# A change to a kernel

A Trainium2 kernel in raw Bass. Each change is traced through the code before it is run; then its result is given, and at the end why.

## The inputs

The reference program's inputs, by name, type and shape:

~~~text
L0_attn_X: float32 [8, 512, 128]
L0_attn_W_in: float32 [128, 4096]
L0_attn_b_in: float32 [4096]
L0_attn_W_out: float32 [1024, 128]
L0_attn_b_out: float32 [128]
L0_ffn_Wr: float32 [48, 128]
L0_ffn_W1: float32 [48, 4, 128, 128]
L0_ffn_b1: float32 [48, 4, 128]
L0_ffn_W2: float32 [48, 4, 128, 32]
L0_ffn_b2: float32 [48, 4, 32]
L1_attn_ln_g: float32 [128]
L1_attn_ln_b: float32 [128]
L1_attn_Wq: float32 [128, 128]
L1_attn_bq: float32 [128]
L1_attn_Wk: float32 [128, 128]
L1_attn_bk: float32 [128]
L1_attn_Wv: float32 [128, 128]
L1_attn_bv: float32 [128]
L1_attn_Wp: float32 [128, 128]
L1_attn_Wo: float32 [128, 128]
L1_attn_bo: float32 [128]
L1_attn_u_bias: float32 [16, 8]
L1_attn_v_bias: float32 [16, 8]
L1_ffn_gate_w: float32 [128, 8]
L1_ffn_w0: float32 [128, 128]
L1_ffn_b0: float32 [128]
L1_ffn_w1: float32 [128, 128]
L1_ffn_b1: float32 [128]
~~~

## The kernel

This version passes the check below. Parts that the changes do not touch are left out, as marked.

~~~python
from collections import deque
from contextlib import ExitStack
import numpy as np
import concourse.bass as bass
from concourse import mybir
ALU = mybir.AluOpType
ACT = mybir.ActivationFunctionType
F32 = mybir.dt.float32
U32 = mybir.dt.uint32
AX_X = mybir.AxisListType.X
P = 128
LN_EPS = 1e-5
POW_EPS = 1e-4
class Line:
    def __init__(self, name, new_sem, in_order=False):
        self.name, self.new_sem, self.in_order, self.last = name, new_sem, in_order, None
        self.queue, self.waited = [], {}
        self.stage("start")
    def stage(self, stage):
        self.sem, self.count = self.new_sem(f"{self.name}_{stage}"), 0
    def wait(self, *tickets):
        for t in tickets:
            if t is None:
                continue
            sem, value = t
            if self.waited.get(sem.name, 0) < value:
                self.waited[sem.name] = value
                self.queue.append(lambda e, s=sem, v=value: e.wait_ge(s, v))
    def do(self, emit, *needs, signal=True):
        self.wait(*needs, self.last if self.in_order else None)
        if not signal:
            self.queue.append(emit)
            return None
        self.count += 1
        sem = self.sem
        self.queue.append(lambda e: emit(e).then_inc(sem, 1))
        self.last = (sem, self.count)
        return self.last
    def dma(self, lane, out, in_, *needs):
        self.wait(*needs)
        lane.total += 16
        self.queue.append(lambda e: e.dma_start(out, in_).then_inc(lane.sem, 16))
        return (lane.sem, lane.total)
    def play(self, engine):
        for step in self.queue:
            step(engine)
class Lane:
    def __init__(self, sem):
        self.sem, self.total = sem, 0
class Machine:
    def __init__(self, nc, ctx):
        self.nc, self.ctx = nc, ctx
        self.pe = Line("pe", self.semaphore)
        self.act = Line("act", self.semaphore)
        self.dve = Line("dve", self.semaphore)
        self.pool = Line("pool", self.semaphore, in_order=True)
        self.sp = Line("sp", self.semaphore)
        self.stage_ctx = None
    def semaphore(self, name):
        return self.ctx.enter_context(self.nc.semaphore(name))
    def lane(self, name):
        return Lane(self.semaphore(name))
    def sb(self, name, shape, dt=F32):
        return self.ctx.enter_context(self.nc.sbuf_tensor(name, shape, dt))
    def stage_sb(self, name, shape, dt=F32):
        return self.stage_ctx.enter_context(self.nc.sbuf_tensor(name, shape, dt))
    def stage(self, name):
        for line in (self.pe, self.act, self.dve, self.pool, self.sp):
            line.stage(name)
    def close_stage(self):
        lines = (self.pe, self.act, self.dve, self.pool)
        last = [(line.sem, line.count) for line in lines if line.count]
        for line in lines + (self.sp,):
            line.wait(*[t for t in last if t[0] is not line.sem])
            line.wait(*[t for t in last if t[0] is line.sem])
    def matmul(self, out, lhsT, rhs, *needs, start=True, stop=True, signal=True):
        return self.pe.do(lambda e: e.matmul(out, lhsT, rhs, start=start, stop=stop), *needs, signal=signal)
    def transpose(self, out, in_, ident, *needs, signal=True):
        return self.pe.do(lambda e: e.transpose(out, in_, ident), *needs, signal=signal)
    def activate(self, out, in_, func, *needs, **kw):
        return self.act.do(lambda e: e.activation(out, in_, func, **kw), *needs)
    def load_table(self, name):
        self.act.do(lambda e: e.preload_act_table_set(name), signal=False)
    def scalar_op(self, line, out, in_, s1, s2, op0, op1, *needs):
        if op1 is None:
            return line.do(lambda e: e.tensor_scalar(out, in_, s1, None, op0), *needs)
        return line.do(lambda e: e.tensor_scalar(out, in_, s1, s2, op0, op1), *needs)
    def tensor_op(self, line, out, a, b, op, *needs):
        return line.do(lambda e: e.tensor_tensor(out, a, b, op), *needs)
    def copy(self, line, out, in_, *needs):
        return line.do(lambda e: e.tensor_copy(out, in_), *needs)
    def memset(self, line, out, value, *needs):
        return line.do(lambda e: e.memset(out, value), *needs)
def make_constants(m):
    k = m.k = {}
    k["ident"], k["ones"] = m.sb("ident", [P, P]), m.sb("ones", [P, P])
    k["eps"] = m.sb("eps_cols", [P, 4])
    a = m.memset(m.pool, k["ident"][:, :], 0.0)
    m.pool.wait(a)
    m.pool.do(lambda e: e.affine_select(out=k["ident"][:, :], in_=k["ident"][:, :], compare_op=ALU.not_equal,
                                        fill=1.0, base=0, pattern=[[-1, P]], channel_multiplier=1))
    m.memset(m.pool, k["ones"][:, :], 1.0)
    m.memset(m.pool, k["eps"][:, 0:1], POW_EPS)
    m.memset(m.pool, k["eps"][:, 1:2], LN_EPS)
    k["ready"] = m.memset(m.pool, k["eps"][:, 2:3], 0.0)
def row_moments(m, x, tmp, n, *needs):
    stats, mv = tmp[0:2]
    for i in range(n):
        t = m.dve.do(lambda e, i=i: e.bn_stats(stats[:, i, :], x[:, i, :]), *needs, *tmp[4])
    m.dve.wait(t)
    for i in range(n):
        t = m.dve.do(lambda e, i=i: e.bn_aggr(mv[:, i, :], stats[:, i, :]))
    return t
def inverse_deviation(m, tmp, n, t):
    _, mv, lg, rstd = tmp[0:4]
    t = m.activate(lg[:, 0:n], mv[:, 0:n, 1], ACT.Ln, t, m.k["ready"], bias=m.k["eps"][:, 1:2])
    return m.activate(rstd[:, 0:n], lg[:, 0:n], ACT.Exp, t, scale=-0.5, bias=m.k["eps"][:, 2:3])
def normalise_rows(m, x, out, tmp, n, t, *needs):
    mv, rstd = tmp[1], tmp[3]
    for i in range(n):
        r = m.scalar_op(m.dve, out[:, i, :], x[:, i, :], mv[:, i, 0:1], rstd[:, i:i + 1],
                        ALU.subtract, ALU.mult, t, *needs)
    tmp[4][:] = [r]
    return r
def ln_buffers(make, name, n):
    return (make(name + "_stats", [P, n, 6]), make(name + "_mv", [P, n, 2]),
            make(name + "_lg", [P, n]), make(name + "_rstd", [P, n]), [])
def distance_attention(m, d, x1):
    B, T, D = d["X"].shape
    H, E = 16, 64
    G = 4
    NG = H // G
    NT = T // P
    sb = m.stage_sb
    k = m.k
    W = sb("a_W_in", [P, 4, H, E])
# ... lines 137 to 143 left out
    X = sb("a_X", [P, 2, NT, D])
    XT = sb("a_XT", [P, T])
    QA = sb("a_QA", [E + 2, 2, G, T])
    KA = sb("a_KA", [E + 2, 2, G, T])
    GT = sb("a_GT", [P, 3, 2, T])
    V = sb("a_V", [P, 2, NT, G, E])
    SQ = sb("a_SQ", [P, 2, 2, T])
    sums_out = sb("a_sums_out", [P, T])
    S = sb("a_S", [P, 2, G, NT, T])
    W2 = sb("a_W2", [P, 2, T])
    WS = sb("a_WS", [P, G, T])
    RR = sb("a_RR", [P, 2, T])
    HT = sb("a_HT", [P, H // 2, T])
    tmp = ln_buffers(sb, "a_ln", NT)
# ... lines 158 to 180 left out
    src = prj_ps[0:E, 0, 0:4 * H].rearrange("p (q o c) -> p o q c", o=2, c=4)
# ... lines 182 to 197 left out
    def prj_bank():
        i = turn["prj"]
        turn["prj"] = 1 - i
        return i, prj_ps[:, i, :], prj_free[i]
    def load_x(b):
        if b < B and b > 0:
            t_x[b % 2] = m.sp.dma(l_x[b % 2], X[:, b % 2, :, :], d["X"][b].rearrange("(n p) d -> p n d", p=P),
                                  x_used.get(b - 2))
    def transpose_x(b):
        i, bank, free = prj_bank()
        for n in range(NT):
            t = m.transpose(bank[:, n * P:(n + 1) * P], X[:, b % 2, n, :], k["ident"][:, :], t_x[b % 2], free,
                            k["ready"], signal=n == NT - 1)
        xT_ready[b] = m.copy(m.dve, XT[:, :], bank, t, xT_used.get(b - 1))
        prj_free[i] = xT_ready[b]
# ... lines 213 to 216 left out
        for part in parts:
# ... lines 218 to 240 left out
        i, bank, free = prj_bank()
        for part in range(2):
# ... lines 243 to 247 left out
        for part, dst in ((0, QA), (1, KA)):
# ... lines 249 to 289 left out
    def weights(u, h):
        s = u % 2
        flat = S[:, s, h, :, :].rearrange("p n t -> p (n t)")
        t = m.activate(flat, flat, ACT.Ln, d2_done[u, h], k["ready"], bias=k["eps"][:, 0:1])
        w_done[u, h] = m.activate(flat, flat, ACT.Exp, t, scale=-2.0, bias=k["eps"][:, 2:3])
    def sum_tiles(u, h):
        s = u % 2
        m.tensor_op(m.pool, W2[:, :, :], S[:, s, h, 0:2, :], S[:, s, h, 2:4, :], ALU.add, w_done[u, h])
        ws_done[u, h] = m.tensor_op(m.pool, WS[:, h, :], W2[:, 0, :], W2[:, 1, :], ALU.add, ws_used[h])
# ... lines 299 to 302 left out
        rows = [slice(0, E), slice(E, P)]
# ... lines 304 to 317 left out
    def divide_pair(u, pr):
        v, c = to_divide[u, pr]
        a = m.activate(RR[:, pr, :], pv_ps[:, 1, :], ACT.Ln, c, rr_used[pr], bias=k["eps"][:, 0:1])
        pv_free[1] = a
        inverse[u, pr] = m.activate(RR[:, pr, :], RR[:, pr, :], ACT.Exp, a, scale=-1.0, bias=k["eps"][:, 2:3])
    def normalise_pair(u, pr):
        ht = HT[:, 2 * (u % NG) + pr, :]
        rr_used[pr] = ht_ready[0] = m.tensor_op(m.dve, ht, ht, RR[:, pr, :], ALU.mult, inverse[u, pr],
                                                to_divide[u, pr][0])
    to_divide, gate_ready, inverse = {}, {}, {}
    rr_used, ht_ready, ws_used, ws_done = [None, None], [None], [None] * G, {}
    def finish_batch(b):
        Y = X[:, b % 2]
        for n in range(NT):
            t_xb = m.tensor_op(m.pool, Y[:, n, :], Y[:, n, :], bo[:, :], ALU.add, t_b, t_x[b % 2], xT_ready[b])
        i, bank, free = prj_bank()
# ... lines 334 to 341 left out
    def normalise_batch(b):
        o = x1[:, b * NT:(b + 1) * NT, :]
        r = x_used[b] = normalise_rows(m, X[:, b % 2], o, tmp, NT, inverse_deviation(m, tmp, NT, moments[0]))
        load_x(b + 2)
        rows = slice(b * T, (b + 1) * T)
        m.sp.dma(out_lane[0], m.x1_dram[rows, :].rearrange("(n p) d -> p n d", p=P), o, r)
        m.sp.dma(out_lane[1], m.acc_dram[0][rows, :].rearrange("(n p) d -> p n d", p=P), o, r)
# ... lines 349 to 357 left out
        now, before, after = u < units, 0 < u <= units, u + 1 < units
# ... lines 359 to 400 left out
def route(m, d, x1):
    E, D = d["Wr"].shape
    T = x1.shape[1] * P
    C = int(1.5 * T / E)
    HALF = T // 2
    k, sb = m.k, m.stage_sb
    assert C == P
    x1T = sb("r_x1T", [P, T])
    Wr = sb("r_Wr", [E, D])
    WrT = sb("r_WrT", [P, 64])
    L = sb("r_L", [P, HALF])
# ... lines 412 to 418 left out
    pick = sb("r_pick", [P, E])
    rows, mx, ex, sm, rs = (sb("r_rows", [E, C]), sb("r_mx", [E, 1]), sb("r_ex", [E, C]), sb("r_sm", [E, 1]),
                            sb("r_rs", [E, 1]))
    ps = m.ps
    mirror = sb("r_mirror", [P, P])
    m.memset(m.pool, mirror[:, :], 0.0)
    t_mirror = m.pool.do(lambda e: e.affine_select(out=mirror[:, :], in_=mirror[:, :], compare_op=ALU.not_equal,
                                                   fill=1.0, base=1 - P, pattern=[[1, P]], channel_multiplier=1))
    lane = m.lane("r_l")
    t_in = m.sp.dma(lane, Wr[:, :], d["Wr"])
    z = m.memset(m.dve, WrT[:, :], 0.0)
    t = m.transpose(ps[0][:, 0, 0:E], Wr[:, :], k["ident"][0:E, 0:E], t_in)
    w = m.copy(m.dve, WrT[:, 0:E], ps[0][:, 0, 0:E], t, z)
    m.memset(m.dve, off[0:64, :], 0.0)
    t_off = m.memset(m.dve, off[64:P, :], float(HALF))
    x1T_ready, free = [], [w, None]
    for q in range(T // 512):
        bank = ps[0][:, q % 2, :]
        for n in range(4):
            t = m.transpose(bank[:, n * P:(n + 1) * P], x1[:, 4 * q + n, :], k["ident"][:, :], free[q % 2],
                            signal=n == 3)
        free[q % 2] = m.copy(m.dve, x1T[:, q * 512:(q + 1) * 512], bank, t)
        x1T_ready.append(free[q % 2])
    for c in range(HALF // 512):
        out = ps[1 + c // 2][:, c % 2, :]
        m.matmul(out[0:64, :], WrT[:, :], x1T[:, c * 512:(c + 1) * 512], w, x1T_ready[-1])
        t = m.matmul(out[64:P, :], WrT[:, :], x1T[:, HALF + c * 512:HALF + (c + 1) * 512])
        last = m.copy(m.dve, L[:, c * 512:(c + 1) * 512], out, t)
    for r in range(C // 8):
        eight = slice(8 * r, 8 * r + 8)
        t = m.dve.do(lambda e, s=eight: e.max(vals[:, s], L[:, :]), last)
        t = m.dve.do(lambda e, s=eight: e.max_index(idx[:, s], vals[:, s], L[:, :]), t)
        last = m.dve.do(lambda e, s=eight: e.match_replace(L[:, :], vals[:, s], L[:, :], -3.0e38), t)
    t = m.copy(m.dve, idxf[:, :], idx[:, :], last)
    t = m.scalar_op(m.dve, idxf[:, :], idxf[:, :], off[:, 0:1], None, ALU.add, None, t, t_off)
    m.transpose(ps[0][:, 0, 0:P], vals[:, :], k["ident"][:, :], t)
    t = m.transpose(ps[0][:, 0, P:2 * P], idxf[:, :], k["ident"][:, :])
    m.copy(m.dve, vT[:, :], ps[0][:, 0, 0:P], t)
    t = m.copy(m.dve, iT[:, :], ps[0][:, 0, P:2 * P])
    m.matmul(ps[3][:, 0, 0:E], mirror[:, :], vT[:, 64:64 + E], t, t_mirror)
    t = m.matmul(ps[3][:, 0, 64:64 + E], mirror[:, :], iT[:, 64:64 + E])
    m.copy(m.dve, vB[:, :], ps[3][:, 0, 0:E], t)
    t = m.copy(m.dve, iB[:, :], ps[3][:, 0, 64:64 + E])
    m.tensor_op(m.dve, ge[:, :], vT[:, 0:E], vB[:, :], ALU.is_ge, t)
    m.tensor_op(m.dve, best[:, :], vT[:, 0:E], vB[:, :], ALU.max)
    t = m.tensor_op(m.dve, dif[:, :], iT[:, 0:E], iB[:, :], ALU.subtract)
    t = m.tensor_op(m.dve, dif[:, :], dif[:, :], ge[:, :], ALU.mult, t)
    t = m.tensor_op(m.dve, pick[:, :], dif[:, :], iB[:, :], ALU.add, t)
    m.routed = m.copy(m.dve, m.token[:, :], pick[:, :], t)
    t = m.transpose(ps[0][0:E, 1, 0:C], best[:, :], k["ident"][:, :], m.routed)
    a = m.copy(m.dve, rows[:, :], ps[0][0:E, 1, 0:C], t)
    t = m.dve.do(lambda e: e.tensor_reduce(mx[:, :], rows[:, :], AX_X, ALU.max), a)
    t = m.scalar_op(m.dve, rows[:, :], rows[:, :], mx[:, 0:1], None, ALU.subtract, None, t)
    t = m.activate(ex[:, :], rows[:, :], ACT.Exp, t, bias=k["eps"][0:E, 2:3], accum_out=sm[:, 0:1])
    t = m.dve.do(lambda e: e.reciprocal(rs[:, :], sm[:, :]), t)
    t = m.scalar_op(m.dve, ex[:, :], ex[:, :], rs[:, 0:1], None, ALU.mult, None, t)
    t = m.transpose(ps[3][:, 1, 0:E], ex[:, :], k["ident"][0:E, 0:E], t)
    m.share_ready = m.copy(m.dve, m.share[:, :], ps[3][:, 1, 0:E], t)
NACC = 4
def experts(m, d):
    E, NS, D, M = d["W1"].shape
    K = d["W2"].shape[3]
    k, sb = m.k, m.stage_sb
    NB = 4
    xg = sb("e_xg", [P, NB, D])
    xgT = sb("e_xgT", [P, NB, P])
    W1 = sb("e_W1", [P, NB, NS, M])
    W2 = sb("e_W2", [P, NB, NS, K])
    b2 = sb("e_b2", [1, NB, NS * K])
    b1r = sb("e_b1r", [P, 2, M])
    b1T = sb("e_b1T", [P, E * NS])
    hT = sb("e_hT", [P, NB, NS, P])
    y = sb("e_y", [P, NACC, NS * K])
    l_b1 = m.lane("e_l_b1")
    l_w = [m.lane(f"e_l_w{i}") for i in range(NB)]
    l_g = [m.lane(f"e_l_g{i}") for i in range(NB)]
    l_s = [m.lane(f"e_l_s{i}") for i in range(NACC)]
    half = E * NS // 2
    t_b1 = m.sp.dma(l_b1, b1r[0:half, :, :], d["b1"].rearrange("e s m -> (e s) m").rearrange("(a r) m -> r a m", a=2))
    for a in range(2):
        t = m.transpose(m.ps[0][:, 0, a * half:(a + 1) * half], b1r[0:half, a, :], k["ident"][0:half, 0:half], t_b1)
    t_b1T = m.copy(m.dve, b1T[:, :], m.ps[0][:, 0, 0:E * NS], t)
    t_w, t_g = {}, {}
    xg_used, w_used, y_sent = {}, {}, {}
    def load(e):
        i = e % NB
        m.sp.wait(w_used.get(e - NB))
        m.sp.dma(l_w[i], W1[:, i, :, :], d["W1"][e].rearrange("s d m -> d s m"))
        m.sp.dma(l_w[i], W2[:, i, :, :], d["W2"][e].rearrange("s m k -> m s k"))
        t_w[e] = m.sp.dma(l_w[i], b2[:, i, :], d["b2"][e].rearrange("(a s) k -> a (s k)", a=1))
        m.pool.wait(m.routed, *m.x1_stored, xg_used.get(e - NB))
        lane = l_g[i]
        lane.total += 16
        m.pool.queue.append(lambda g, e=e, i=i, lane=lane: g.indirect_dma_start(
            xg[:, i, :], None, m.x1_dram[:, :], bass.IndirectOffsetOnAxis(m.token[:, e:e + 1], 0)).then_inc(lane.sem, 16))
        t_g[e] = (lane.sem, lane.total)
    evac = {}
    ps_free = {}
    def transpose_in(e):
        i = e % NB
        bank = m.ps[0][:, e % 2, 0:P]
        t = m.transpose(bank, xg[:, i, :], k["ident"][:, :], t_g[e], ps_free.get(("x", e % 2)), t_b1T)
        xg_used[e] = t
        v = m.copy(m.dve, xgT[:, i, :], bank, t, w_used.get(e - NB))
        ps_free["x", e % 2] = v
        evac[e] = v
    def hidden(e):
        i = e % NB
        bank = m.ps[1][:, e % 2, :]
        for s in range(NS):
            t = m.matmul(bank[:, s * P:(s + 1) * P], W1[:, i, s, :], xgT[:, i, :], t_w[e], evac[e],
                         ps_free.get(("h", e % 2)), signal=s == NS - 1)
        for s in range(NS):
            a = m.activate(hT[:, i, s, :], bank[:, s * P:(s + 1) * P], ACT.Gelu, t, t_b1T, w_used.get(e - NB),
                           bias=b1T[:, e * NS + s:e * NS + s + 1])
        ps_free["h", e % 2] = a
        return a
    def output(e, a):
        i, j = e % NB, e % NACC
        bank = m.ps[2][:, e % 2, 0:NS * K]
        t = m.matmul(bank, k["ones"][0:1, :], b2[:, i, :], t_w[e], ps_free.get(("y", e % 2)), start=True, stop=False,
                     signal=False)
        for s in range(NS):
            t = m.matmul(bank[:, s * K:(s + 1) * K], hT[:, i, s, :], W2[:, i, s, :], a, start=False, stop=s == NS - 1,
                         signal=s == NS - 1)
        w_used[e] = t
        v = m.scalar_op(m.dve, y[:, j, :], bank, m.share[:, e:e + 1], None, ALU.mult, None, t, m.share_ready,
                        y_sent.get(e - NACC))
        ps_free["y", e % 2] = v
        lane = l_s[j]
        m.pool.wait(v, y_sent.get(e - NACC), *m.x1_stored, m.zeroed)
        lane.total += 16
        m.pool.queue.append(lambda g, e=e, j=j, lane=lane: g.indirect_dma_start(
            m.acc_dram[j][:, :], bass.IndirectOffsetOnAxis(m.token[:, e:e + 1], 0), y[:, j, :], None,
            compute_op=ALU.add).then_inc(lane.sem, 16))
        y_sent[e] = (lane.sem, lane.total)
    act_done = {}
    for e in range(NB - 1):
        load(e)
    for e in range(E + 1):
        if e < E:
            transpose_in(e)
            act_done[e] = hidden(e)
        if e > 0:
            output(e - 1, act_done[e - 1])
        if e + NB - 1 < E:
            load(e + NB - 1)
    m.scattered = [y_sent[e] for e in range(E - NACC, E)]
class Joiner:
    def __init__(self, m, x2):
        self.m, self.x2 = m, x2
        sb = m.stage_sb
        self.A = sb("j_A", [P, 1, NACC, 4, P])
        self.tmp = ln_buffers(sb, "j_ln", 4)
        self.lane = m.lane("j_l")
        self.used, self.ready = None, {}
    def steps(self, b, x2_free=None):
        m, NT = self.m, 4
        a = self.A[:, 0]
        m.pool.wait(*m.scattered, self.used)
        for j in range(NACC):
            t = m.pool.dma(self.lane, a[:, j], m.acc_dram[j][b * NT * P:(b + 1) * NT * P, :]
                           .rearrange("(n p) d -> p n d", p=P))
        yield
        u = m.tensor_op(m.dve, a[:, 0], a[:, 0], a[:, 1], ALU.add, t)
        v = m.tensor_op(m.dve, a[:, 2], a[:, 2], a[:, 3], ALU.add)
        t = m.tensor_op(m.dve, a[:, 0], a[:, 0], a[:, 2], ALU.add, u, v)
        t = row_moments(m, a[:, 0], self.tmp, NT, t)
        yield
        t = inverse_deviation(m, self.tmp, NT, t)
        self.used = self.ready[b] = normalise_rows(m, a[:, 0], self.x2[:, b % 3], self.tmp, NT, t, x2_free)
        yield
def relative_attention(m, d, dffn, out):
    B, T, D, H = 8, 512, 128, 16
    DH = D // H
    NT = T // P
    HB = H // 2
    SCALE = float(DH) ** -0.5
    LEFT = [(0, 0, 3), (1, 3, 2), (2, 5, 1)]
    RIGHT = [(0, 0), (1, 1), (2, 2), (0, 3), (1, 4), (0, 5)]
    ROWS = 6 * DH
    BF16 = mybir.dt.bfloat16
    k, sb = m.k, m.stage_sb
    x2 = sb("c_x2", [P, 3, NT, D])
    joiner = Joiner(m, x2)
    ffn = GatedLayers(m, dffn, out)
    Wq, Wk, Wp, Wv, Wo = (sb("c_" + n, [P, D]) for n in ("Wq", "Wk", "Wp", "Wv", "Wo"))
    rows = sb("c_rows", [1, 6, D])
    cols = sb("c_cols", [P, 6])
    bv, bo = sb("c_bv", [P, D]), sb("c_bo", [P, D])
    peT = sb("c_peT", [P, T])
    XN = sb("c_XN", [P, NT, D])
    XNT = sb("c_XNT", [P, T])
    PART = sb("c_PART", [P, 3, 3, T], BF16)
    RES = sb("c_RES", [P, 2, T])
    QU = sb("c_QU", [P, 2, HB, T], BF16)
    QV = sb("c_QV", [P, 2, HB, T], BF16)
    KR = sb("c_KR", [P, 2, HB // 2, T], BF16)
    PR = sb("c_PR", [P, H // 2, T], BF16)
    V = sb("c_V", [P, 2, NT, H, 32])
    fold = sb("c_fold", [P, DH + 1])
    NU, NK = 2, 3
    U = sb("c_U", [P, NU, NT, T + 1])
    SK = sb("c_SK", [P, NK, NT, T])
    TS = sb("c_TS", [P, 2, NT, T])
    MX = sb("c_MX", [P, 2, NT])
    EX = sb("c_EX", [P, 2, NT, T])
    OT = sb("c_OT", [P, T])
    RS = sb("c_RS", [P, NT])
    HD = sb("c_HD", [P, NT, H, DH])
    HDT = sb("c_HDT", [P, T])
    Y = sb("c_Y", [P, NT, D])
    tmp = ln_buffers(sb, "c_ln", NT)
    tmp2 = ln_buffers(sb, "c_ln2", NT)
    u_ps = [m.ps[0][:, 0, :], m.ps[0][:, 1, :]]
    c_ps = [m.ps[1][:, 0, :], m.ps[1][:, 1, :]]
    t_ps = m.ps[2]
    o_ps, j_ps = m.ps[3][:, 0, :], m.ps[3][:, 1, :]
    n_view = j_ps[:, 0:NT * (DH + 1)].rearrange("p (n c) -> p n c", n=NT)
    l_in = m.lane("c_l_in")
    for tile, name in ((Wq, "Wq"), (Wk, "Wk"), (Wp, "Wp"), (Wv, "Wv"), (Wo, "Wo")):
        m.sp.dma(l_in, tile[:, :], d[name])
    for n, name in enumerate(("bq", "bk", None, None, "ln_g", "ln_b")):
        if name:
            m.sp.dma(l_in, rows[:, n, :], d[name].rearrange("(a e) -> a e", a=1))
    m.sp.dma(l_in, rows[:, 2, :], d["u_bias"].rearrange("(a h) e -> a (h e)", a=1))
    m.sp.dma(l_in, rows[:, 3, :], d["v_bias"].rearrange("(a h) e -> a (h e)", a=1))
    m.sp.dma(l_in, bv[:, :], d["bv"].rearrange("(a e) -> a e", a=1).broadcast_to([P, D]))
    m.sp.dma(l_in, bo[:, :], d["bo"].rearrange("(a e) -> a e", a=1).broadcast_to([P, D]))
    t_in = m.sp.dma(l_in, peT[:, :], d["peT"])
    m.memset(m.pool, U[:, :, :, 0:1], 0.0)
    m.memset(m.pool, QU[:, :, :, :], 0.0)
    m.memset(m.pool, QV[:, :, :, :], 0.0)
    m.memset(m.pool, KR[:, :, :, :], 0.0)
    m.memset(m.pool, PR[:, :, :], 0.0)
    m.memset(m.pool, V[:, :, :, :, DH + 1:32], 0.0)
    m.memset(m.pool, V[:, :, :, :, DH:DH + 1], 1.0)
    m.memset(m.pool, fold[:, :], 0.0)
    for q in range(4):
        z = m.pool.do(lambda e, q=q: e.affine_select(
            out=fold[:, :], in_=fold[:, :], compare_op=ALU.not_equal, fill=1.0, base=-32 * q,
            pattern=[[-1, DH + 1]], channel_multiplier=1))
    m.tensor_op(m.dve, rows[:, 2, :], rows[:, 0, :], rows[:, 2, :], ALU.add, t_in)
    t = m.tensor_op(m.dve, rows[:, 3, :], rows[:, 0, :], rows[:, 3, :], ALU.add)
    for n, src in enumerate((2, 3, 1, 4, 5)):
        c = m.matmul(j_ps[:, n:n + 1], rows[:, src, :], k["ones"][0:1, 0:1], t)
    cols_ready = m.copy(m.dve, cols[:, 0:5], j_ps[:, 0:5], c)
    st = {"j": cols_ready, "t": None, "u": [None, None], "c": [None, None], "o": None, "ot": None}
    part_sent = [None]
    stack_lane = m.lane("c_l_parts")
    stack_used = {}
    def split(n, bank, bias, t):
        hi = m.activate(PART[:, n, 0, :], bank, ACT.Identity, t, cols_ready, part_sent[0], bias=bias)
        m.dve.wait(hi, split_used[n % 2])
        left = m.dve.do(lambda e: e.scalar_tensor_tensor(RES[:, n % 2, :], bank, bias, PART[:, n, 0, :],
                                                        ALU.add, ALU.subtract), t)
        mid = m.activate(PART[:, n, 1, :], RES[:, n % 2, :], ACT.Copy, left)
        low = m.tensor_op(m.dve, PART[:, n, 2, :], RES[:, n % 2, :], PART[:, n, 1, :], ALU.subtract, mid)
        split_used[n % 2] = low
        return left, low
    split_used = [None, None]
    def stack_rows(n):
        return m.stack_dram[n].rearrange("(h j e) t -> j h e t", j=6, e=DH)
    def send_parts(n, left, *needs):
        for j, part in enumerate((0, 0, 0, 1, 1, 2) if left else (0, 1, 2, 0, 1, 0)):
            t = m.pool.dma(stack_lane, stack_rows(n)[j], PART[:, n, part, :], *needs)
        return t
    def stack_half(n, half, odd):
        v = m.stack_dram[n].rearrange("(q o r) t -> o r q t", o=2, r=ROWS)[odd]
        return v[:, half * (HB // 2):(half + 1) * (HB // 2), :]
    t = m.matmul(j_ps, Wp[:, :], peT[:, :], t_in, st["j"])
    m.memset(m.dve, cols[:, 5:6], 0.0)
    m.act.wait((m.dve.sem, m.dve.count))
    m.dve.wait((m.dve.sem, m.dve.count))
    left, low = split(2, j_ps, cols[:, 5:6], t)
    st["j"] = left
    part_sent[0] = t = send_parts(2, False, low)
    for odd in range(2):
        v = m.stack_dram[2].rearrange("(q o r) t -> o r q t", o=2, r=ROWS)[odd]
        t = m.pool.dma(stack_lane, PR[64 * odd:64 * odd + ROWS, :, :], v, t, z)
        pr_loaded = t
    sent_read = [t]
    l_store = [m.lane(f"c_l_store{i}") for i in range(NU)]
    l_fetch = [m.lane(f"c_l_fetch{i}") for i in range(NK)]
    l_stack = [m.lane(f"c_l_stack{i}") for i in range(2)]
    stored, fetched, sk_used = {}, {}, {}
    ts_ready, ts_used, ex_ready, pv_done, hd_used = {}, {}, {}, {}, [None]
    stacks, sent, v_ready, users = {}, {}, {}, {}
    def prepare(b):
        x = x2[:, b % 3]
        t = row_moments(m, x, tmp, NT, joiner.ready[b])
        yield
        t = inverse_deviation(m, tmp, NT, t)
        r = normalise_rows(m, x, XN, tmp, NT, t, st.get("xn"))
        yield
        for n in range(NT):
            t = m.transpose(j_ps[:, n * P:(n + 1) * P], XN[:, n, :], k["ident"][:, :], r, st["j"], signal=n == NT - 1)
        st["xn"] = t
        xt = m.scalar_op(m.dve, XNT[:, :], j_ps, cols[:, 3:4], cols[:, 4:5], ALU.mult, ALU.add, t, cols_ready,
                         st.get("xnt"))
        st["j"] = xt
        yield
        t = m.matmul(j_ps, Wq[:, :], XNT[:, :], xt, st["j"])
        _, low = split(0, j_ps, cols[:, 0:1], t)
        st["j"], low = split(1, j_ps, cols[:, 1:2], t)
        send_parts(0, True, low, sent_read[0])
        yield
        send_parts(1, True, low)
        yield
        t = m.matmul(j_ps, Wk[:, :], XNT[:, :], st["j"])
        st["j"], low = split(2, j_ps, cols[:, 2:3], t)
        sent[b] = part_sent[0] = send_parts(2, False, low)
        yield
        for n in range(NT):
            t = m.matmul(j_ps[:, n * P:(n + 1) * P], XNT[:, n * P:(n + 1) * P], Wv[:, :], st["j"])
        st["xnt"] = t
        for n in range(NT):
            v = m.tensor_op(m.dve, V[:, b % 2, n, :, 0:DH], j_ps[:, n * P:(n + 1) * P].rearrange("p (h e) -> p h e", h=H),
                            bv[:, :].rearrange("p (h e) -> p h e", h=H), ALU.add, t, users.get((b - 2, "pv")), z)
        st["j"] = v_ready[b] = v
        yield
    def load_stacks(c):
        b, half = divmod(c, 2)
# ... lines 742 to 752 left out
    def positions(w, n):
        b, h = divmod(w, H)
        c, g = w // HB, h % HB
        i, j2, j = w % NU, w % NK, n % 2
        t = m.matmul(u_ps[j], QV[:, c % 2, g, n * P:(n + 1) * P], PR[:, h // 2, :], stacks[c], pr_loaded, st["u"][j])
        a = st["u"][j] = m.activate(U[:, i, n, 1:T + 1], u_ps[j], ACT.Copy, t, z, stored.get(w - NU))
        if n == NT - 1:
            stack_used[c, "pos"] = t
            stored[w] = m.act.dma(l_store[i], m.shift_dram[j2].rearrange("(n p) c -> p n c", p=P), U[:, i, :, :], a,
                                 fetched.get(w - NK))
    def fetch(w):
        j2 = w % NK
        flat = m.shift_dram[j2].rearrange("a c -> (a c)")[T:T + T * T]
        fetched[w] = m.sp.dma(l_fetch[j2], SK[:, j2, :, :], flat.rearrange("(n p c) -> p n c", p=P, c=T), stored[w],
                              sk_used.get(w - NK))
    def scores(w, n):
        b, h = divmod(w, H)
        c, g = w // HB, h % HB
        i, s, j = w % NK, w % 2, n % 2
        t = m.matmul(c_ps[j], QU[:, c % 2, g, n * P:(n + 1) * P], KR[:, c % 2, g // 2, :], stacks[c], st["c"][j])
        m.dve.wait(t, fetched[w], ts_used.get(w - 2))
        v = st["c"][j] = m.dve.do(lambda e: e.tensor_tensor_reduce(
            TS[:, s, n, :], c_ps[j], SK[:, i, n, :], 1.0, -3.0e38, ALU.add, ALU.max, MX[:, s, n:n + 1]))
        stack_used[c, "content"] = t
        sk_used[w] = v
    def less_max(w):
        s = w % 2
        for n in range(NT):
            v = m.scalar_op(m.dve, TS[:, s, n, :], TS[:, s, n, :], MX[:, s, n:n + 1], None, ALU.subtract, None,
                            sk_used[w])
        ts_ready[w] = v
    def turn_exp(w, half):
        s = w % 2
        for c in range(2):
            jb = 2 * half + c
            for n in range(NT):
                t = m.transpose(t_ps[:, c, n * P:(n + 1) * P], TS[:, s, n, jb * P:(jb + 1) * P], k["ident"][:, :],
                                ts_ready[w], st["t"], signal=n == NT - 1)
        a = m.activate(EX[:, s, 2 * half:2 * half + 2, :], t_ps[:, :, :], ACT.Exp, t, pv_done.get(w - 2),
                       scale=SCALE, bias=k["eps"][:, 2:3])
        st["t"] = a
        ts_used[w] = t
        ex_ready[w] = a
    def apply(w):
        b, h = divmod(w, H)
        for jb in range(NT):
            t = m.matmul(o_ps[32 * jb:32 * jb + 32, :], V[:, b % 2, jb, h, :], EX[:, w % 2, jb, :], ex_ready[w],
                         v_ready[b], st["o"])
        pv_done[w] = users[b, "pv"] = t
        ot_ready[w] = st["o"] = m.copy(m.dve, OT[:, :], o_ps, t, st["ot"])
# ... lines 803 to 816 left out
    def finish(b, hd_ready):
# ... lines 818 to 824 left out
        st["j"] = v = m.copy(m.dve, HDT[:, :], j_ps, t, st.get("hdt"))
        yield
        for n in range(NT):
            t = m.matmul(j_ps[:, n * P:(n + 1) * P], HDT[:, n * P:(n + 1) * P], Wo[:, :], v, st["j"])
        st["hdt"] = t
        st["j"] = v = m.tensor_op(m.dve, Y[:, :, :], j_ps.rearrange("p (n c) -> p n c", n=NT), Y[:, :, :],
                                  ALU.add, t, xb)
        t = row_moments(m, Y, tmp2, NT, v)
        yield
        t = inverse_deviation(m, tmp2, NT, t)
        st["y"] = normalise_rows(m, Y, ffn.x3, tmp2, NT, t, ffn.x3_used)
        yield
        yield from ffn.steps(b, st, j_ps, st["y"])
    x2_used = {}
    tasks = deque()
    def run_pieces(count):
        while tasks and count:
            if next(tasks[0], "end") == "end":
                tasks.popleft()
            else:
                count -= 1
    W = B * H
    LEAD = 3
    m.load_table("natural_log_exp_and_others")
    tasks.extend([joiner.steps(0), prepare(0)])
    run_pieces(-1)
    load_stacks(0)
    for step in range(W + LEAD + 3):
# ... lines 853 to 856 left out
        if new % H == LEAD + 1 and b + 1 < B:
            tasks.extend([joiner.steps(b + 1, x2_used.get(b - 2)), prepare(b + 1)])
        if new % H == H - 2 and b + 1 < B:
            while b + 1 not in v_ready:
# ... lines 861 to 876 left out
        if 0 <= applied < W:
            fold_apply(applied)
        run_pieces(2)
    run_pieces(-1)
class GatedLayers:
    def __init__(self, m, d, out):
        self.m, self.out = m, out
        D, E = d["gate_w"].shape
        self.D, self.E, self.NT = D, E, 4
        NT, sb = self.NT, m.stage_sb
        self.x3, self.x3_used = sb("f_x3", [P, NT, D]), None
        raw = sb("f_raw", [P, 2, D])
        self.WT = sb("f_WT", [P, 2 * D + E])
        self.bb = sb("f_bb", [P, 2 * D])
        self.XT = sb("f_XT", [P, NT, P])
        self.PRE = sb("f_PRE", [P, NT, 2 * D])
        self.LG, self.cmp = sb("f_LG", [P, NT, E]), sb("f_cmp", [P, NT, E])
        self.red, self.inv, self.rank, self.m0, self.m1 = (sb("f_" + n, [P, NT]) for n in
                                                            ("red", "inv", "rank", "m0", "m1"))
        self.coef = sb("f_coef", [P, 2, NT])
        self.Y = sb("f_Y", [P, NT, D])
        self.O = sb("f_O", [P, NT, D])
        self.tmp = ln_buffers(sb, "f_ln", NT)
        self.l_out = m.lane("f_l_out")
        self.sent = self.lg_used = self.xt_used = None
        lane = m.lane("f_l")
        m.sp.dma(lane, raw[:, 0, :], d["w0"])
        m.sp.dma(lane, raw[:, 1, :], d["w1"])
        m.sp.dma(lane, self.WT[:, 2 * D:2 * D + E], d["gate_w"])
        m.sp.dma(lane, self.bb[:, 0:D], d["b0"].rearrange("(a e) -> a e", a=1).broadcast_to([P, D]))
        t_in = m.sp.dma(lane, self.bb[:, D:2 * D], d["b1"].rearrange("(a e) -> a e", a=1).broadcast_to([P, D]))
        for n in range(2):
            t = m.transpose(m.ps[0][:, 0, n * P:(n + 1) * P], raw[:, n, :], m.k["ident"][:, :], t_in)
        self.ready = m.copy(m.dve, self.WT[:, 0:2 * D], m.ps[0][:, 0, 0:2 * D], t)
    def steps(self, b, st, bank, x3_ready):
        m, D, E, NT, k = self.m, self.D, self.E, self.NT, self.m.k
        x3, LG, PRE, Y, coef, red, cmp = self.x3, self.LG, self.PRE, self.Y, self.coef, self.red, self.cmp
        for n in range(NT):
            t = m.transpose(bank[:, n * P:(n + 1) * P], x3[:, n, :], k["ident"][:, :], x3_ready, st["j"],
                            signal=n == NT - 1)
        st["j"] = xt = m.copy(m.dve, self.XT[:, :, :], bank.rearrange("p (n c) -> p n c", n=NT), t, self.xt_used)
        yield
        for n in range(NT):
            ps = bank[:, 0:2 * D + E]
            t = m.matmul(ps, self.XT[:, n, :], self.WT[:, :], xt, self.ready, st["j"])
            m.copy(m.dve, LG[:, n, :], ps[:, 2 * D:2 * D + E], t)
            st["j"] = pre = m.tensor_op(m.dve, PRE[:, n, :], ps[:, 0:2 * D], self.bb[:, :], ALU.add)
            yield
        self.xt_used = t
        def over_experts(col):
            return col.unsqueeze(2).broadcast_to([P, NT, E])
        t = m.dve.do(lambda e: e.tensor_reduce(red[:, :], LG[:, :, :], AX_X, ALU.max), pre)
        lg = m.tensor_op(m.dve, LG[:, :, :], LG[:, :, :], over_experts(red[:, :]), ALU.subtract, t)
        yield
        ex = m.activate(LG[:, :, :], LG[:, :, :], ACT.Exp, lg, bias=k["eps"][:, 2:3])
        a = m.activate(PRE[:, :, :], PRE[:, :, :], ACT.Silu, pre)
        m.load_table("natural_log_exp_and_others")
        yield
        t = m.dve.do(lambda e: e.tensor_reduce(red[:, :], LG[:, :, :], AX_X, ALU.add), ex)
        t = m.dve.do(lambda e: e.reciprocal(self.inv[:, :], red[:, :]), t)
        t = m.tensor_op(m.dve, LG[:, :, :], LG[:, :, :], over_experts(self.inv[:, :]), ALU.mult, t)
        r = m.dve.do(lambda e: e.tensor_reduce(red[:, :], LG[:, :, 1:E], AX_X, ALU.max), t)
        m.tensor_op(m.dve, cmp[:, :, 2:E], LG[:, :, 2:E], LG[:, :, 1:2].broadcast_to([P, NT, E - 2]), ALU.is_gt)
        t = m.tensor_op(m.dve, cmp[:, :, 1], LG[:, :, 0], LG[:, :, 1], ALU.is_ge)
        u = m.tensor_op(m.dve, self.m0[:, :], LG[:, :, 0], red[:, :], ALU.is_ge, r)
        t = m.dve.do(lambda e: e.tensor_reduce(self.rank[:, :], cmp[:, :, 1:E], AX_X, ALU.add), t)
        m.tensor_op(m.dve, coef[:, 0, :], LG[:, :, 0], self.m0[:, :], ALU.mult, u)
        t = m.scalar_op(m.dve, self.m1[:, :], self.rank[:, :], 1.0, None, ALU.is_equal, None, t)
        c = m.tensor_op(m.dve, coef[:, 1, :], LG[:, :, 1], self.m1[:, :], ALU.mult, t)
        yield
        for n in range(NT):
            t = m.scalar_op(m.dve, Y[:, n, :], PRE[:, n, 0:D], coef[:, 0, n:n + 1], None, ALU.mult, None, a, c)
        m.dve.wait(t)
        for n in range(NT):
            t = m.dve.do(lambda e, n=n: e.scalar_tensor_tensor(Y[:, n, :], PRE[:, n, D:2 * D], coef[:, 1, n:n + 1],
                                                              Y[:, n, :], ALU.mult, ALU.add))
        t = self.x3_used = m.tensor_op(m.dve, Y[:, :, :], Y[:, :, :], x3[:, :, :], ALU.add, t)
        yield
        t = row_moments(m, Y, self.tmp, NT, t)
        yield
        t = inverse_deviation(m, self.tmp, NT, t)
        r = normalise_rows(m, Y, self.O, self.tmp, NT, t, self.sent)
        self.sent = m.sp.dma(self.l_out, self.out[b].rearrange("(n p) d -> p n d", p=P), self.O[:, :, :], r)
        m.final = self.sent
        yield
def two_layers_kernel(nc, ins, out):
    B, T, D = ins["L0_attn_X"].shape
    rows = B * T
    NTT = rows // P
    def part(prefix):
        return {n[len(prefix):]: ap for n, ap in ins.items() if n.startswith(prefix)}
    with ExitStack() as ctx:
        m = Machine(nc, ctx)
        m.ps = [ctx.enter_context(nc.psum_tensor(f"ps{i}", [P, 2, 512], F32)) for i in range(4)]
        m.x1_dram = nc.dram_tensor("x1_dram", (rows, D), F32, kind="Internal").ap()
        m.acc_dram = [nc.dram_tensor(f"acc_dram{j}", (rows, D), F32, kind="Internal").ap() for j in range(NACC)]
        m.shift_dram = [nc.dram_tensor(f"shift_dram{j}", (T, T + 1), F32, kind="Internal").ap() for j in range(3)]
        m.stack_dram = [nc.dram_tensor(f"stack_dram{j}", (16 * 48, T), mybir.dt.bfloat16, kind="Internal").ap()
                        for j in range(3)]
        make_constants(m)
        m.token = m.sb("token", [P, 48], U32)
        m.share = m.sb("share", [P, 48])
        with ExitStack() as x1_ctx:
            xA = x1_ctx.enter_context(nc.sbuf_tensor("x_a", [P, NTT, D], F32))
            zeros = x1_ctx.enter_context(nc.sbuf_tensor("zeros", [P, D], F32))
            z = m.memset(m.pool, zeros[:, :], 0.0)
            l_zero = m.lane("l_zero")
            for j in range(1, NACC):
                for q in range(NTT // 4):
                    m.zeroed = m.sp.dma(l_zero, m.acc_dram[j][q * 4 * P:(q + 1) * 4 * P, :]
                                        .rearrange("(p n) d -> p n d", p=P), zeros[:, :].unsqueeze(1).broadcast_to([P, 4, D]), z)
            with ExitStack() as m.stage_ctx:
                m.stage("dist")
                distance_attention(m, part("L0_attn_"), xA)
                m.close_stage()
            with ExitStack() as m.stage_ctx:
                m.stage("route")
                route(m, part("L0_ffn_"), xA)
                m.close_stage()
            with ExitStack() as m.stage_ctx:
                m.stage("experts")
                experts(m, part("L0_ffn_"))
                m.close_stage()
        with ExitStack() as m.stage_ctx:
            m.stage("rel")
            relative_attention(m, dict(part("L1_attn_"), peT=ins["peT"]), part("L1_ffn_"), out)
            m.sp.wait(m.final)
        with nc.Block() as block:
            block.sync(lambda e: m.sp.play(e))
            block.gpsimd(lambda e: m.pool.play(e))
            block.scalar(lambda e: m.act.play(e))
            block.vector(lambda e: m.dve.play(e))
            block.tensor(lambda e: m.pe.play(e))
_INS = ["L0_attn_X", "L0_attn_W_in", "L0_attn_b_in", "L0_attn_W_out", "L0_attn_b_out", "L0_ffn_Wr", "L0_ffn_W1",
        "L0_ffn_b1", "L0_ffn_W2", "L0_ffn_b2", "L1_attn_ln_g", "L1_attn_ln_b", "L1_attn_Wq", "L1_attn_bq",
        "L1_attn_Wk", "L1_attn_bk", "L1_attn_Wv", "L1_attn_bv", "L1_attn_Wp", "L1_attn_Wo", "L1_attn_bo",
        "L1_attn_u_bias", "L1_attn_v_bias", "L1_ffn_gate_w", "L1_ffn_w0", "L1_ffn_b0", "L1_ffn_w1", "L1_ffn_b1"]
def position_table(length, width):
    pos = np.arange(length, dtype=np.float32)[:, None]
    div = np.exp(np.arange(0, width, 2, dtype=np.float32) * np.float32(-np.log(10000.0) / width)).astype(np.float32)
    ang = (pos * div).astype(np.float32)
    pe = np.stack([np.sin(ang), np.cos(ang)], axis=-1).reshape(length, width).astype(np.float32)
    return np.ascontiguousarray(pe.T)
def kernel(**inputs):
    import concourse.bacc as _bacc
    from concourse.bass_utils import run_bass_kernel_spmd as _run
    nc = _bacc.Bacc("TRN2", target_bir_lowering=False, num_devices=1)
    arrays, args = {}, {}
    for name in _INS:
        a = np.ascontiguousarray(inputs[name])
        arrays[f"in_{name}"] = a
        args[name] = nc.dram_tensor(f"in_{name}", a.shape, mybir.dt.from_np(a.dtype), kind="ExternalInput").ap()
    shape = tuple(inputs["L0_attn_X"].shape)
    peT = position_table(shape[1], shape[2])
    arrays["in_peT"] = peT
    args["peT"] = nc.dram_tensor("in_peT", peT.shape, F32, kind="ExternalInput").ap()
    out = nc.dram_tensor("out", shape, F32, kind="ExternalOutput").ap()
# ... lines 1034 to 1037 left out
~~~

## The check

Each version is built for the chip and then run in the instruction-level simulator with its race detector on. The run must end, and the outputs must be finite and agree with the reference within bounds. A version can fail by a data race, a semaphore race, a deadlock, NaN or inf, wrong values, a read of memory that it has not written, or a refusal by the build. The simulator fills memory that was never written with NaN and refuses most reads of bytes that still belong to an earlier tile.

## Change 1, to the kernel above

~~~diff
--- before.py
+++ after.py
@@ -427,7 +427,7 @@
     lane = m.lane("r_l")
     t_in = m.sp.dma(lane, Wr[:, :], d["Wr"])
     z = m.memset(m.dve, WrT[:, :], 0.0)
-    t = m.transpose(ps[0][:, 0, 0:E], Wr[:, :], k["ident"][0:E, 0:E], t_in)
+    t = m.transpose(ps[0][:, 0, 0:E], Wr[:, :], k["ident"][0:E, 0:E], t_in, m.bank_read)
     w = m.copy(m.dve, WrT[:, 0:E], ps[0][:, 0, 0:E], t, z)
     m.memset(m.dve, off[0:64, :], 0.0)
     t_off = m.memset(m.dve, off[64:P, :], float(HALF))
@@ -475,11 +475,11 @@
     t = m.transpose(ps[3][:, 1, 0:E], ex[:, :], k["ident"][0:E, 0:E], t)
     m.share_ready = m.copy(m.dve, m.share[:, :], ps[3][:, 1, 0:E], t)
 NACC = 4
-def experts(m, d):
+def experts(m, d, beside):
     E, NS, D, M = d["W1"].shape
     K = d["W2"].shape[3]
     k, sb = m.k, m.stage_sb
-    NB = 4
+    NB = 8
     xg = sb("e_xg", [P, NB, D])
     xgT = sb("e_xgT", [P, NB, P])
     W1 = sb("e_W1", [P, NB, NS, M])
@@ -497,15 +497,17 @@
     t_b1 = m.sp.dma(l_b1, b1r[0:half, :, :], d["b1"].rearrange("e s m -> (e s) m").rearrange("(a r) m -> r a m", a=2))
     for a in range(2):
         t = m.transpose(m.ps[0][:, 0, a * half:(a + 1) * half], b1r[0:half, a, :], k["ident"][0:half, 0:half], t_b1)
-    t_b1T = m.copy(m.dve, b1T[:, :], m.ps[0][:, 0, 0:E * NS], t)
+    m.bank_read = t_b1T = m.copy(m.dve, b1T[:, :], m.ps[0][:, 0, 0:E * NS], t)
     t_w, t_g = {}, {}
     xg_used, w_used, y_sent = {}, {}, {}
-    def load(e):
+    def load_weights(e):
         i = e % NB
         m.sp.wait(w_used.get(e - NB))
         m.sp.dma(l_w[i], W1[:, i, :, :], d["W1"][e].rearrange("s d m -> d s m"))
         m.sp.dma(l_w[i], W2[:, i, :, :], d["W2"][e].rearrange("s m k -> m s k"))
         t_w[e] = m.sp.dma(l_w[i], b2[:, i, :], d["b2"][e].rearrange("(a s) k -> a (s k)", a=1))
+    def gather(e):
+        i = e % NB
         m.pool.wait(m.routed, *m.x1_stored, xg_used.get(e - NB))
         lane = l_g[i]
         lane.total += 16
@@ -554,16 +556,25 @@
         y_sent[e] = (lane.sem, lane.total)
     act_done = {}
     for e in range(NB - 1):
-        load(e)
+        load_weights(e)
+    yield
+    for e in range(NB - 1):
+        gather(e)
+    transpose_in(0)
     for e in range(E + 1):
+        if e + 1 < E:
+            transpose_in(e + 1)
         if e < E:
-            transpose_in(e)
             act_done[e] = hidden(e)
         if e > 0:
             output(e - 1, act_done[e - 1])
         if e + NB - 1 < E:
-            load(e + NB - 1)
+            load_weights(e + NB - 1)
+            gather(e + NB - 1)
+        if e == NB:
+            beside()
     m.scattered = [y_sent[e] for e in range(E - NACC, E)]
+    yield
 class Joiner:
     def __init__(self, m, x2):
         self.m, self.x2 = m, x2
@@ -588,7 +599,7 @@
         t = inverse_deviation(m, self.tmp, NT, t)
         self.used = self.ready[b] = normalise_rows(m, a[:, 0], self.x2[:, b % 3], self.tmp, NT, t, x2_free)
         yield
-def relative_attention(m, d, dffn, out):
+def relative_attention(m, d, dffn, out, x1):
     B, T, D, H = 8, 512, 128, 16
     DH = D // H
     NT = T // P
@@ -599,16 +610,11 @@
     ROWS = 6 * DH
     BF16 = mybir.dt.bfloat16
     k, sb = m.k, m.stage_sb
-    x2 = sb("c_x2", [P, 3, NT, D])
-    joiner = Joiner(m, x2)
-    ffn = GatedLayers(m, dffn, out)
     Wq, Wk, Wp, Wv, Wo = (sb("c_" + n, [P, D]) for n in ("Wq", "Wk", "Wp", "Wv", "Wo"))
     rows = sb("c_rows", [1, 6, D])
     cols = sb("c_cols", [P, 6])
     bv, bo = sb("c_bv", [P, D]), sb("c_bo", [P, D])
     peT = sb("c_peT", [P, T])
-    XN = sb("c_XN", [P, NT, D])
-    XNT = sb("c_XNT", [P, T])
     PART = sb("c_PART", [P, 3, 3, T], BF16)
     RES = sb("c_RES", [P, 2, T])
     QU = sb("c_QU", [P, 2, HB, T], BF16)
@@ -617,19 +623,7 @@
     PR = sb("c_PR", [P, H // 2, T], BF16)
     V = sb("c_V", [P, 2, NT, H, 32])
     fold = sb("c_fold", [P, DH + 1])
-    NU, NK = 2, 3
-    U = sb("c_U", [P, NU, NT, T + 1])
-    SK = sb("c_SK", [P, NK, NT, T])
-    TS = sb("c_TS", [P, 2, NT, T])
-    MX = sb("c_MX", [P, 2, NT])
-    EX = sb("c_EX", [P, 2, NT, T])
-    OT = sb("c_OT", [P, T])
-    RS = sb("c_RS", [P, NT])
-    HD = sb("c_HD", [P, NT, H, DH])
-    HDT = sb("c_HDT", [P, T])
-    Y = sb("c_Y", [P, NT, D])
-    tmp = ln_buffers(sb, "c_ln", NT)
-    tmp2 = ln_buffers(sb, "c_ln2", NT)
+    ffn = GatedLayers(m, dffn, out)
     u_ps = [m.ps[0][:, 0, :], m.ps[0][:, 1, :]]
     c_ps = [m.ps[1][:, 0, :], m.ps[1][:, 1, :]]
     t_ps = m.ps[2]
@@ -646,7 +640,6 @@
     m.sp.dma(l_in, bv[:, :], d["bv"].rearrange("(a e) -> a e", a=1).broadcast_to([P, D]))
     m.sp.dma(l_in, bo[:, :], d["bo"].rearrange("(a e) -> a e", a=1).broadcast_to([P, D]))
     t_in = m.sp.dma(l_in, peT[:, :], d["peT"])
-    m.memset(m.pool, U[:, :, :, 0:1], 0.0)
     m.memset(m.pool, QU[:, :, :, :], 0.0)
     m.memset(m.pool, QV[:, :, :, :], 0.0)
     m.memset(m.pool, KR[:, :, :, :], 0.0)
@@ -658,11 +651,13 @@
         z = m.pool.do(lambda e, q=q: e.affine_select(
             out=fold[:, :], in_=fold[:, :], compare_op=ALU.not_equal, fill=1.0, base=-32 * q,
             pattern=[[-1, DH + 1]], channel_multiplier=1))
+    yield
     m.tensor_op(m.dve, rows[:, 2, :], rows[:, 0, :], rows[:, 2, :], ALU.add, t_in)
     t = m.tensor_op(m.dve, rows[:, 3, :], rows[:, 0, :], rows[:, 3, :], ALU.add)
     for n, src in enumerate((2, 3, 1, 4, 5)):
-        c = m.matmul(j_ps[:, n:n + 1], rows[:, src, :], k["ones"][0:1, 0:1], t)
+        c = m.matmul(j_ps[:, n:n + 1], rows[:, src, :], k["ones"][0:1, 0:1], t, m.share_ready)
     cols_ready = m.copy(m.dve, cols[:, 0:5], j_ps[:, 0:5], c)
+    ffn.turn_weights(o_ps)
     st = {"j": cols_ready, "t": None, "u": [None, None], "c": [None, None], "o": None, "ot": None}
     part_sent = [None]
     stack_lane = m.lane("c_l_parts")
@@ -698,6 +693,27 @@
         t = m.pool.dma(stack_lane, PR[64 * odd:64 * odd + ROWS, :, :], v, t, z)
         pr_loaded = t
     sent_read = [t]
+    yield
+    sb = m.stage_sb
+    x2 = sb("c_x2", [P, 3, NT, D])
+    joiner = Joiner(m, x2)
+    XN = sb("c_XN", [P, NT, D])
+    XNT = sb("c_XNT", [P, T])
+    NU, NK = 2, 3
+    U = sb("c_U", [P, NU, NT, T + 1])
+    SK = sb("c_SK", [P, NK, NT, T])
+    TS = x1.rearrange("p (s n r) d -> p s n (r d)", s=2, n=NT)
+    MX = sb("c_MX", [P, 2, NT])
+    EX = sb("c_EX", [P, 2, NT, T])
+    OT = sb("c_OT", [P, T])
+    RS = sb("c_RS", [P, NT])
+    HD = sb("c_HD", [P, NT, H, DH])
+    HDT = sb("c_HDT", [P, T])
+    Y = sb("c_Y", [P, NT, D])
+    tmp = ln_buffers(sb, "c_ln", NT)
+    tmp2 = ln_buffers(sb, "c_ln2", NT)
+    ffn.place_buffers()
+    z = m.memset(m.pool, U[:, :, :, 0:1], 0.0)
     l_store = [m.lane(f"c_l_store{i}") for i in range(NU)]
     l_fetch = [m.lane(f"c_l_fetch{i}") for i in range(NK)]
     l_stack = [m.lane(f"c_l_stack{i}") for i in range(2)]
@@ -883,11 +899,25 @@
         self.m, self.out = m, out
         D, E = d["gate_w"].shape
         self.D, self.E, self.NT = D, E, 4
-        NT, sb = self.NT, m.stage_sb
-        self.x3, self.x3_used = sb("f_x3", [P, NT, D]), None
-        raw = sb("f_raw", [P, 2, D])
+        sb = m.stage_sb
+        self.raw = raw = sb("f_raw", [P, 2, D])
         self.WT = sb("f_WT", [P, 2 * D + E])
         self.bb = sb("f_bb", [P, 2 * D])
+        lane = m.lane("f_l")
+        m.sp.dma(lane, raw[:, 0, :], d["w0"])
+        m.sp.dma(lane, raw[:, 1, :], d["w1"])
+        m.sp.dma(lane, self.WT[:, 2 * D:2 * D + E], d["gate_w"])
+        m.sp.dma(lane, self.bb[:, 0:D], d["b0"].rearrange("(a e) -> a e", a=1).broadcast_to([P, D]))
+        self.loaded = m.sp.dma(lane, self.bb[:, D:2 * D], d["b1"].rearrange("(a e) -> a e", a=1).broadcast_to([P, D]))
+    def turn_weights(self, bank):
+        m, D = self.m, self.D
+        for n in range(2):
+            t = m.transpose(bank[:, n * P:(n + 1) * P], self.raw[:, n, :], m.k["ident"][:, :], self.loaded)
+        self.ready = m.copy(m.dve, self.WT[:, 0:2 * D], bank[:, 0:2 * D], t)
+    def place_buffers(self):
+        m, D, E, NT = self.m, self.D, self.E, self.NT
+        sb = m.stage_sb
+        self.x3, self.x3_used = sb("f_x3", [P, NT, D]), None
         self.XT = sb("f_XT", [P, NT, P])
         self.PRE = sb("f_PRE", [P, NT, 2 * D])
         self.LG, self.cmp = sb("f_LG", [P, NT, E]), sb("f_cmp", [P, NT, E])
@@ -899,15 +929,6 @@
         self.tmp = ln_buffers(sb, "f_ln", NT)
         self.l_out = m.lane("f_l_out")
         self.sent = self.lg_used = self.xt_used = None
-        lane = m.lane("f_l")
-        m.sp.dma(lane, raw[:, 0, :], d["w0"])
-        m.sp.dma(lane, raw[:, 1, :], d["w1"])
-        m.sp.dma(lane, self.WT[:, 2 * D:2 * D + E], d["gate_w"])
-        m.sp.dma(lane, self.bb[:, 0:D], d["b0"].rearrange("(a e) -> a e", a=1).broadcast_to([P, D]))
-        t_in = m.sp.dma(lane, self.bb[:, D:2 * D], d["b1"].rearrange("(a e) -> a e", a=1).broadcast_to([P, D]))
-        for n in range(2):
-            t = m.transpose(m.ps[0][:, 0, n * P:(n + 1) * P], raw[:, n, :], m.k["ident"][:, :], t_in)
-        self.ready = m.copy(m.dve, self.WT[:, 0:2 * D], m.ps[0][:, 0, 0:2 * D], t)
     def steps(self, b, st, bank, x3_ready):
         m, D, E, NT, k = self.m, self.D, self.E, self.NT, self.m.k
         x3, LG, PRE, Y, coef, red, cmp = self.x3, self.LG, self.PRE, self.Y, self.coef, self.red, self.cmp
@@ -976,30 +997,34 @@
         make_constants(m)
         m.token = m.sb("token", [P, 48], U32)
         m.share = m.sb("share", [P, 48])
-        with ExitStack() as x1_ctx:
-            xA = x1_ctx.enter_context(nc.sbuf_tensor("x_a", [P, NTT, D], F32))
-            zeros = x1_ctx.enter_context(nc.sbuf_tensor("zeros", [P, D], F32))
-            z = m.memset(m.pool, zeros[:, :], 0.0)
-            l_zero = m.lane("l_zero")
-            for j in range(1, NACC):
-                for q in range(NTT // 4):
-                    m.zeroed = m.sp.dma(l_zero, m.acc_dram[j][q * 4 * P:(q + 1) * 4 * P, :]
-                                        .rearrange("(p n) d -> p n d", p=P), zeros[:, :].unsqueeze(1).broadcast_to([P, 4, D]), z)
+        x1 = m.sb("x1", [P, NTT, D])
+        zeros = m.sb("zeros", [P, D])
+        z = m.memset(m.pool, zeros[:, :], 0.0)
+        l_zero = m.lane("l_zero")
+        for j in range(1, NACC):
+            for q in range(NTT // 4):
+                m.zeroed = m.sp.dma(l_zero, m.acc_dram[j][q * 4 * P:(q + 1) * 4 * P, :]
+                                    .rearrange("(p n) d -> p n d", p=P),
+                                    zeros[:, :].unsqueeze(1).broadcast_to([P, 4, D]), z)
+        with ExitStack() as m.stage_ctx:
+            m.stage("dist")
+            distance_attention(m, part("L0_attn_"), x1)
+            m.close_stage()
+        with ExitStack() as m.stage_ctx:
+            m.stage("route")
+            relative = relative_attention(m, dict(part("L1_attn_"), peT=ins["peT"]), part("L1_ffn_"), out, x1)
+            next(relative)
+            layer_ctx = m.stage_ctx
             with ExitStack() as m.stage_ctx:
-                m.stage("dist")
-                distance_attention(m, part("L0_attn_"), xA)
+                experts_run = experts(m, part("L0_ffn_"), lambda: next(relative))
+                next(experts_run)
+                route(m, part("L0_ffn_"), x1)
+                m.stage("experts")
+                next(experts_run)
                 m.close_stage()
-            with ExitStack() as m.stage_ctx:
-                m.stage("route")
-                route(m, part("L0_ffn_"), xA)
-                m.close_stage()
-            with ExitStack() as m.stage_ctx:
-                m.stage("experts")
-                experts(m, part("L0_ffn_"))
-                m.close_stage()
-        with ExitStack() as m.stage_ctx:
+            m.stage_ctx = layer_ctx
             m.stage("rel")
-            relative_attention(m, dict(part("L1_attn_"), peT=ins["peT"]), part("L1_ffn_"), out)
+            next(relative, None)
             m.sp.wait(m.final)
         with nc.Block() as block:
             block.sync(lambda e: m.sp.play(e))
~~~

### Trace

1. Hunks in order.
   - `route`: the first transpose into `ps[0][:,0]` gains `m.bank_read`.
   - `experts`: becomes a generator; `NB` goes from 4 to 8 (xg, xgT, W1, W2, b2, hT, lanes `e_l_w`, `e_l_g`). `m.bank_read` is named. `load` splits in two, transposes run one expert ahead, and `beside()` runs at e = 8.
   - `relative_attention`: a generator in three segments. Weights, PART to fold, and the GatedLayers weights come first; setup math is second; x2, U, SK, EX and the rest are third. `TS` becomes a view of `x1`, U's memset moves, and `ps[3]` takes the early work.
   - `GatedLayers`: split into load, `turn_weights(o_ps)` and `place_buffers`.
   - Main: `x1` and `zeros` live for the whole kernel. The `close_stage` between route and experts goes, and so does the one-by-one nesting of stages.

2. Generator order. The first `next(relative)` stops after fold. The first `next(experts_run)` has set `m.bank_read` and queued weights 0..6. Then come `route` and the second `next(experts_run)`, in which e = 8 calls `next(relative)` for segment 2. That call ends at the yield after `sent_read`. `m.scattered` is set before experts' last yield. `next(relative, None)` then runs the rest. The yields in `steps`, `prepare` and `finish` belong to nested functions. Every name is set before its use.

3. Which ExitStack receives the tiles? `sb = m.stage_sb` reads `self.stage_ctx` at call time. Segment 1 allocates in the outer stack, and experts and route in the inner one. Segment 2 allocates no tile, only lane `c_l_parts` through `m.ctx`. Segment 3 runs after `m.stage_ctx = layer_ctx`. No relative tile dies with the inner stack.

4. Space in segment 3. `x1` (32·128·4 = 16384 B) replaces TS (2·4·512·4 = 16384 B), and zeros adds 512 B. With constants about 1424, x1 and zeros 16896, layer tiles about 90720 and later tiles about 97340, the total is about 206380 B. The Trainium skill gives about 208 KiB usable, 212992 B. Inner stage: base about 109040, experts at most 52992 (NS=4), route about 31000 including estimates for its omitted tiles, so about 193000. Both fit.

5. Removing the route close: can experts write a PSUM bank that DVE still reads?
   - `transpose_in(0)` writes `ps[0][:,0]` after `t_g[0]`, and that gather waits `m.routed`, later on DVE than the vT and iT copies.
   - `transpose_in(1)` writes `ps[0][:,1]`, last read by the `rows` copy. PE's preceding route transpose into `ps[3][:,1]` waits for the softmax chain that begins at that copy.
   - `ps[1]` and `ps[2]` held the logits, copied to L before top-k, also behind PE's waits.
   The dropped barrier is covered by these waits.

6. The early b1 transposes and route share `ps[0][:,0]`. The b1T copy is `m.bank_read`, and the Wr transpose waits it. The copy to WrT is `free[0]`. Bank 1 starts with None, but experts' first segment never touches it. Closed.

7. The expert loop with eight slots.
   - Start: weights and gathers 0..6, transpose 0.
   - e=0: transpose 1, hidden 0, load and gather 7.
   - e=1: transpose 2, hidden 1, output 0, load 8 into slot 0. SP waits `w_used[0]`, just set; the gather waits `xg_used[0]`.
   - e=8: transpose 9 into xgT slot 1 waits `w_used[1]`, and bank 1 waits `ps_free["x",1]` from transpose 7.
   - e=40: the last load is 47. e=47 makes no transpose; e=48 runs output 47.
   Every ticket exists when requested. Each `e_l_w` and `e_l_g` lane is reused only after PE waited its former total, so there is no mixed count.

8. Could the look-ahead deadlock? PE order is transpose e+1, hidden e, output e-1. DVE order is the xgT copy for e+1, then y for e-1. Pool scatters e-1 and then gathers e+7. Transpose e+1 needs a gather queued six trips earlier, or one of the initial ones. In trip 8 the segment 2 pool DMAs follow scatter 7 and gather 15; their `low` ticket depends on PE, ACT and DVE work already ahead in those queues. No cycle appears.

9. Segment 2 banks. The first j_ps write waits `m.share_ready`, the last route read of `ps[3][:,1]`. Before `turn_weights` writes o_ps, PE has passed that same wait, later than the vB and iB copies. Experts uses only ps[0], ps[1] and ps[2]. `apply` first writes o_ps with `st["o"]` None; `v_ready` is a DVE ticket after the ready copy. Raw, WT and bb are covered by `self.loaded`; rows and peT by `t_in`. Closed.

10. Memory zeroing and `z`. QU, QV, KR, PR, V and fold are now zeroed under the route pool semaphore, after the dist close. PR's load uses the old `z`. Closures later see the new `z`, U's memset, on an in-order pool line that waits `self.last`. It is therefore a later ticket that implies the old one. The omitted `load_stacks` may use it; not judged.

11. TS over x1: who still reads x1? Route's PE transposes precede DVE's top-k. The two output DMAs read x1; gathers wait `m.x1_stored` (assigned in omitted lines). The first TS write follows gather, experts, joiner and `fetched[w]`. The shape is (s=2, n=4, r=4) by 128, giving rows of 512 contiguous floats, legal for PE and DVE. Columns are written and their maxima taken before `less_max`. `rearrange` on a tensor is a documented form.

12. Segment 3 over freed expert memory. `close_stage` waits engines, not the last four scatters, which read y. Is anything written before `m.pool.wait(*m.scattered, …)`? Only U's column 0 memset. Relative to the inner base, U starts at 6144+8192+192+2048+2048 = 18624, with column elements at 18624+2052k, the last at 32988. With NS=4, y starts at 50944; with NS=2, at 34176. Neither is touched. Only NS=1 (y at 25792..27840, element 26832) would collide, and the code slices NS pieces per bank. U's body and SK are written after the joiner chain, which includes the scatter wait. W1, W2, b2 and xg DMAs were all awaited by PE.

13. Close after experts. Pool's experts count is 0, so it is skipped, but its last route operations precede U's memset on an in-order line, and `t_mirror` was awaited by PE. ACT, DVE and PE have experts tickets later than their route ones. Segment 2's counts are included.

14. Weighing. No ordering, space or legality fault follows from the printed lines. The riskiest new access is the reuse of expert memory while the last scatters still read y. It is closed by `m.pool.wait(*m.scattered, self.used)` together with U's column addresses for NS of 2 or 4. Next is TS in x1, closed by the gather's wait on `m.x1_stored`. The remaining doubt is the omitted lines. The forecast is a pass.

Verdict before the run: it passes the check (chance of passing: 82 in 100).

### Result

The version passed the check.

## Why change 1 passed

A near version failed with a data race:

~~~text
PsumBankConflict: PSUM bank conflict (core 0): PE WRITE(ps0) and the earlier DVE READ(ps0) both use PSUM bank 0, partitions 0-31, and nothing orders them: the earlier instruction is DVE instruction #1044 and engine PE is only synchronized with DVE instructions through #1043.
Prior Instruction I-8500 : DVE TensorCopy wait:S[pe_route]>=2 out=[dt.float32@e_b1T_set:[[192, 128], [1, 192]]] in=[dt.float32@ps0_set:[[1024, 128], [1, 192]]]  update:S[dve_route]++1
[cut]
~~~

From that version to this one:

~~~diff
--- before.py
+++ after.py
@@ -428,5 +428,5 @@
     t_in = m.sp.dma(lane, Wr[:, :], d["Wr"])
     z = m.memset(m.dve, WrT[:, :], 0.0)
-    t = m.transpose(ps[0][:, 0, 0:E], Wr[:, :], k["ident"][0:E, 0:E], t_in)
+    t = m.transpose(ps[0][:, 0, 0:E], Wr[:, :], k["ident"][0:E, 0:E], t_in, m.bank_read)
     w = m.copy(m.dve, WrT[:, 0:E], ps[0][:, 0, 0:E], t, z)
     m.memset(m.dve, off[0:64, :], 0.0)
@@ -498,5 +498,5 @@
     for a in range(2):
         t = m.transpose(m.ps[0][:, 0, a * half:(a + 1) * half], b1r[0:half, a, :], k["ident"][0:half, 0:half], t_b1)
-    t_b1T = m.copy(m.dve, b1T[:, :], m.ps[0][:, 0, 0:E * NS], t)
+    m.bank_read = t_b1T = m.copy(m.dve, b1T[:, :], m.ps[0][:, 0, 0:E * NS], t)
     t_w, t_g = {}, {}
     xg_used, w_used, y_sent = {}, {}, {}
~~~

The easiest place to break is `ps[0][:, 0]`. The first part of `experts` now runs before `route`. Its two b1 transposes fill columns 0:192, DVE copies them to `b1T`, and `route` then has PE write `ps[0][:, 0, 0:E]`. Program order on PE does not cover a DVE read.

The decisive wait is `m.bank_read`, the ticket of that copy, in the Wr transpose. `t_in` orders only the load of Wr.

The near version lacks both the name and the wait. Its message names this pair: the DVE TensorCopy into `e_b1T_set` is instruction #1044, and PE is synchronized with DVE only through #1043. The new wait brings PE to that copy.

The rule comes from the message (both instructions use bank 0, partitions 0-31, and nothing orders them). The Trainium skill's PSUM page agrees: two engines on one bank and quadrant at once raise `PSUM_COLLISION`.

Before the change, `route` came first. A `close_stage()` stood between it and the b1 transposes, and `transpose_in` waited on `t_b1T` before PE wrote `ps[0]` again. In the new order `free[0]` starts as `w`, which follows the Wr transpose, so the rest of `route` inherits the order.

On a chip. No chip run of this version is shown, and a pass in the simulator leaves that open.

The trace in hindsight. The forecast was right. Step 6 decided it: "The b1T copy is `m.bank_read`, and the Wr transpose waits it." Recounted: U's column elements run from 18624 to 32988, `y` starts at 50944 for NS=4, and the last load is 47, at e=40. Step 12 left NS open; the message's 192 columns with `token` 48 wide give NS=4, so `y` lies clear of U's memset. Step 11 relied on `m.x1_stored`, whose assignment is left out, and step 4 estimated route's omitted tiles. The pass settles both for the simulator. Step 14 ranked the scatter reuse as riskiest, though the near version's run shows that losing the `ps[0]` wait fails; no run shown removes the scatter wait.

To carry over. When part of a stage is hoisted ahead of another that shares its PSUM bank, find the hoisted part's last reader of that bank on another engine and check that the next PE write is ordered after that reader, for instance by a wait, direct or through other waits, on that reader's ticket or a later one of its engine, and not only after its own input load.
